# A change to a kernel

A Trainium2 kernel in raw Bass. Each change is traced through the code before it is run; then its result is given, and at the end why.

## The inputs

From the reference program:

~~~python
kernel_name = 'mk_flamingo_gated_d1_seqx_r4_667d55'
~~~

The reference program's inputs, by name, type and shape:

~~~text
x: float32 [8, 112, 256]
ctx_1024: float32 [8, 375, 256]
g_xattn: float32 [1]
g_ffn: float32 [1]
L0_xattn_Wq: float32 [256, 256]
L0_xattn_bq: float32 [256]
L0_xattn_Wk: float32 [256, 256]
L0_xattn_bk: float32 [256]
L0_xattn_Wv: float32 [256, 256]
L0_xattn_bv: float32 [256]
L0_xattn_Wo: float32 [256, 256]
L0_xattn_bo: float32 [256]
L0_ffn_gate_w: float32 [256, 8]
L0_ffn_gate_b: float32 [8]
L0_ffn_sw1: float32 [1, 256, 512]
L0_ffn_sb1: float32 [1, 512]
L0_ffn_sw2: float32 [1, 256, 256]
L0_ffn_sb2: float32 [1, 256]
L0_ffn_rw1: float32 [8, 256, 512]
L0_ffn_rb1: float32 [8, 512]
L0_ffn_rw2: float32 [8, 256, 256]
L0_ffn_rb2: float32 [8, 256]
~~~

## The kernel

This version passes the check below. Parts that the changes do not touch are left out, as marked.

~~~python
# ... lines 1 to 6 stand in the diff
ACT = mybir.ActivationFunctionType
AX = mybir.AxisListType
B, S, D = 8, 112, 256
HEADS, HD = 16, 16
KC = D // 128
TOK = B * S
HALF = TOK // 2
G = 4
NG = HEADS // G
E = 9
ER = 8
F = 256
PIECES = 3
PW = 512
# ... lines 21 to 29 stand in the diff
        def sem(name):
            return ctx.enter_context(nc.semaphore(name))
        x_sb = sb("x_sb", [S, B, D])
        w_hi = sb("w_hi", [128, E * PIECES * PW], F32R)
        w_lo = sb("w_lo", [128, E * PIECES * PW], F32R)
        ident = sb("ident", [128, 128])
        ones_r = sb("ones_r", [128, 128], F32R)
        gate_cols = sb("gate_cols", [128, 2])
        tanh_gate = sb("tanh_gate", [128, 2])
# ... lines 39 to 68 left out
        early = att.enter_context(ExitStack())
        xhat = sb("xhat", [S, B, D], scope=early)
        early.close()
# ... lines 72 to 101 stand in the diff
        sc_ps = [grid(bank[n], S, G, S) for n in (0, 1)]
        pT_ps = [grid(bank[n], S, G, S) for n in (2, 3)]
        oT_ps = grid(bank[4], 128, KC, S)
# ... lines 105 to 113 stand in the diff
        s_ctx = [sem(f"ctx_in{n}") for n in range(2)]
        s_raw = [sem(f"raw_in{j}") for j in range(PIECES)]
# ... lines 116 to 122 stand in the diff
        s_q, s_qt = sem("q_projected"), sem("qT_ready")
        s_tg = sem("tanh_gate_ready")
        s_qn = sem("q_now_ready")
        s_vp = sem("v_pad_ready")
        s_kd = [sem(f"k_diag_in{g}") for g in range(NG)]
        s_sc, s_mk, s_sh, s_ex, s_sum = (
            sem("scores_ready"), sem("scores_masked"), sem("scores_shifted"),
            sem("probs_ready"), sem("sums_ready"))
        s_pt, s_pts, s_pv = sem("probs_transposed"), sem("pT_ready"), sem("pv_done")
        s_rs, s_re, s_rt, s_rts = (
            sem("rsum_ready"), sem("rexp_ready"), sem("rsum_transposed"), sem("rT_ready"))
# ... lines 134 to 147 stand in the diff
            return slice(HD * (h % 8), HD * (h % 8) + HD)
        @block.sync
        def _(sp):
# ... lines 151 to 153 left out
            sp.dma_start(bqk_sb[:, :, :], bqk).then_inc(s_small, 16)
            sp.dma_start(bvo_sb[:, :, :], bvo.partition_broadcast(S)).then_inc(s_small, 16)
# ... lines 156 to 173 left out
            with sp.Fori(0, B // 2 - 1) as p:
                for j in range(PIECES):
                    load_weights(2 * p + 1, j)
                for g in range(NG):
                    sp.wait_ge(s_sc, NG * (2 * p + 1) + g + 1)
                    load_keys(p + 1, g)
                    if g:
                        load_weights(2 * p + 2, g - 1)
            for e in (B - 1, B):
                for j in range(PIECES):
# ... lines 184 to 199 stand in the diff
            nc.gpsimd.memset(ident[:, :], 0.0).then_inc(s_const, 1)
            nc.gpsimd.memset(mask[:, :], 0.0).then_inc(s_const, 1)
            pool.wait_ge(s_const, 2)
            nc.gpsimd.affine_select(out=ident[:, :], in_=ident[:, :], compare_op=ALU.not_equal, fill=1.0,
                                    base=0, pattern=[[-1, 128]], channel_multiplier=1).then_inc(s_const, 1)
            nc.gpsimd.affine_select(out=mask[:, :], in_=mask[:, :], compare_op=ALU.is_ge, fill=NEG,
                                    base=0, pattern=[[-1, S]], channel_multiplier=1).then_inc(s_const, 1)
            nc.gpsimd.memset(k_diag[:, :, :, :, :], 0.0).then_inc(s_zero, 1)
            nc.gpsimd.memset(v_pad[:, :, :, :, :], 0.0).then_inc(s_const, 1)
            nc.gpsimd.memset(ones_r[:, :].bitcast(F32), 1.0).then_inc(s_const, 1)
            def split(e, j):
                    at = bass.ds(PW * (PIECES * e + j), PW)
                    pool.wait_ge(s_whi, PIECES * e + j + 1)
                    nc.gpsimd.tensor_tensor(w_lo[:, at], raw[:, j, :], w_hi[:, at], ALU.subtract)\
                        .then_inc(s_wlo, 1)
            def shift(b, g):
                pool.wait_ge(s_mk, NG * b + g + 1)
# ... lines 217 to 222 stand in the diff
                    if g:
                        split(b, g - 1)
            for j in range(PIECES):
# ... lines 226 to 237 stand in the diff
                for k in range(KC):
                    last = nc.tensor.matmul(ps[:, 0:HALF], w[:, k, m * 128:(m + 1) * 128],
# ... lines 240 to 346 left out
            for n in range(2):
                for b in range(4 * n, 4 * n + 4):
                    pe.wait_ge(s_xh, B + b + 1)
                    for k in range(KC):
                        mm = nc.tensor.transpose(bank[2 * n + k][:, (b % 4) * S:(b % 4 + 1) * S],
                                                 x2n[:, b, k * 128:(k + 1) * 128], ident[0:S, 0:S])
# ... lines 353 to 411 stand in the diff
            for n in range(2):
                act.dma_start(ctxT_sb[:, :, n * HALF:(n + 1) * HALF], ctxT[:, :, n * HALF:(n + 1) * HALF])\
# ... lines 414 to 416 left out
            for n in range(2):
                for m in range(KC):
                    t = 2 * n + m
                    act.wait_ge(s_k, t + 1)
                    nc.scalar.activation(kT[:, m, n * HALF:(n + 1) * HALF], bank[t][:, 0:HALF], ACT.Identity,
                                         bias=bqk_sb[:, 1, m:m + 1]).then_inc(s_kt, 1)
# ... lines 423 to 465 left out
            def attend(i, now=True, before=True, more=True, first=False, second=False):
# ... lines 467 to 480 left out
                    act.wait_ge(s_pv, NG * i)
                if now:
# ... lines 483 to 489 stand in the diff
            with act.Fori(2, B - 1) as i:
                attend(i)
            attend(B - 1, more=False)
            attend(B, now=False, more=False)
# ... lines 494 to 527 stand in the diff
                for b in range(B):
                    if times == 0:
                        if b % (B // 2) == 0:
                            dve.wait_ge(s_x[b // (B // 2)], 16)
                        nc.vector.bn_stats(stats[:, b, :], src[:, b, :]).then_inc(s_st, 1)
# ... lines 533 to 600 left out
            dve.wait_ge(s_const, 4)
            attend(0, before=False, last=False, first=True)
            attend(1, last=False, second=True)
            with dve.Fori(2, B) as i:
                attend(i)
# ... lines 606 to 623 stand in the diff
                ins.then_inc(s_chain, 1)
# ... lines 625 to 631 stand in the diff
            step(nc.vector.tensor_reduce(gsum[:, :], pg[:, :, :], AX.X, ALU.max))
            nc.vector.tensor_tensor(pg[:, :, :], pg[:, :, :], over_e(gsum[:, :]), ALU.subtract).then_inc(s_gexp, 1)
# ... lines 634 to 637 left out
            for n in range(2):
# ... lines 639 to 643 left out
                step(nc.vector.tensor_reduce(first[:, :], eq[:, :, :], AX.X, ALU.min))
                step(nc.vector.tensor_tensor(hot[:, n, :, :], eq[:, :, :], over_e(first[:, :]), ALU.is_equal))
# ... lines 646 to 689 stand in the diff
    import concourse.bacc as bacc
    from concourse.bass_utils import run_bass_kernel_spmd
# ... lines 692 to 698 left out
    ctx = a["ctx_1024"][:, :S, :].transpose(2, 0, 1).reshape(D, TOK)
    arrays = {
# ... lines 701 to 705 left out
        "bvo": np.stack([a["L0_xattn_bv"], a["L0_xattn_bo"]]),
        "gates": np.concatenate([a["g_xattn"], a["g_ffn"]]),
# ... lines 708 to 715 stand in the diff
    out = nc.dram_tensor("out", (B, S, D), F32, kind="ExternalOutput").ap()
    block_kernel(nc, *aps, out)
    r = run_bass_kernel_spmd(nc, [{f"in_{n}": v for n, v in arrays.items()}], core_ids=[0])
    return r.results[0]["out"]
~~~

## The check

Each version is built for the chip and then run in the instruction-level simulator with its race detector on. The run must end, and the outputs must be finite and agree with the reference within bounds. A version can fail by a data race, a semaphore race, a deadlock, NaN or inf, wrong values, a read of memory that it has not written, or a refusal by the build. The simulator fills memory that was never written with NaN and refuses most reads of bytes that still belong to an earlier tile.

## Change 1, to the kernel above

~~~diff
--- before.py
+++ after.py
@@ -1,6 +1,9 @@
 from contextlib import ExitStack
 import concourse.bass as bass
 from concourse import mybir
+BF16 = mybir.dt.bfloat16
+I32 = mybir.dt.int32
+U32 = mybir.dt.uint32
 F32 = mybir.dt.float32
 F32R = mybir.dt.float32r
 ALU = mybir.AluOpType
@@ -21,9 +24,12 @@
 EPS = 1e-5
 NEG = -1e30
 LEAST = -3e38
-BIAS_ROWS = E * 2 * F // 128
-BIAS2_ROWS = E * D // 128
-def block_kernel(nc, x, ctxT, wqT, wkT, wvT, woT, bqk, bvo, gates, gate_w, gate_b, w_all, b_all, out):
+PART = 128
+TOP = 2
+NT = TOP * TOK // PART + ER - 1
+NV = 4
+def block_kernel(nc, x, ctxT, wqT, wkT, wvT, woT, bqk, bvo, gates, gate_w, gate_b, w_all, b_routed,
+                 b1_shared, b2_shared, out):
     with ExitStack() as ctx:
         def sb(name, shape, dt=F32, scope=ctx):
             return scope.enter_context(nc.sbuf_tensor(name, shape, dt))
@@ -72,30 +78,87 @@
         probs = sb("probs", [S, NG, G, S], scope=att)
         att.close()
         x2n = sb("x2n", [S, B, D])
-        x2T = sb("x2T", [128, KC, TOK])
-        x2T_hi = sb("x2T_hi", [128, KC, TOK], F32R)
-        x2T_lo = sb("x2T_lo", [128, KC, TOK], F32R)
         gw_sb = sb("gw_sb", [128, KC, ER])
         gb_sb = sb("gb_sb", [S, ER])
-        b_rows = sb("b_rows", [BIAS_ROWS + BIAS2_ROWS, 128])
-        b_rows_hi = sb("b_rows_hi", [BIAS_ROWS + BIAS2_ROWS, 128], F32R)
-        b_rows_lo = sb("b_rows_lo", [BIAS_ROWS + BIAS2_ROWS, 128], F32R)
-        bias = sb("bias", [128, E * (2 * F + D)], F32R)
+        b1s = sb("b1s", [128, 2 * KC])
+        b1s_half = sb("b1s_half", [128, KC])
+        b2s = sb("b2s", [S, D])
+        bias = sb("bias", [128, 2 * F + D], F32R)
         pg = sb("pg", [S, B, ER])
         pg2 = sb("pg2", [S, B, ER])
-        top = sb("top", [S, 2, B])
+        top = sb("top", [S, TOP, B])
         gsum = sb("gsum", [S, B])
         eq = sb("eq", [S, B, ER])
         first = sb("first", [S, B])
-        hot = sb("hot", [S, 2, B, ER])
+        hot = sb("hot", [S, TOP, B, ER])
+        both = sb("both", [S, 2 * B, ER], BF16)
         iota8 = sb("iota8", [S, B, ER])
-        cw = sb("cw", [S, B, E])
-        acc = sb("acc", [S, B, D])
-        th = sb("th", [S, 2, F])
-        ug = sb("ug", [S, 2, F])
-        gg = sb("gg", [S, 2, F])
-        gT_hi = sb("gT_hi", [128, 2, 2, S], F32R)
-        gT_lo = sb("gT_lo", [128, 2, 2, S], F32R)
+        before = sb("before", [S, S], BF16)
+        ones_b = sb("ones_b", [S, 128], BF16)
+        iota_j = sb("iota_j", [128, ER, 7])
+        less = sb("less", [128, ER, ER])
+        iota_t = sb("iota_t", [128, NT, ER])
+        iota_tok = sb("iota_tok", [S, NT])
+        iota_p = sb("iota_p", [S, PART])
+        row8 = sb("row8", [128, 1])
+        dump = sb("dump", [128, 1])
+        cnt_gt = sb("cnt_gt", [128, ER, 7])
+        tiles = sb("tiles", [128, ER])
+        t_less = sb("t_less", [128, ER, ER])
+        tile0 = sb("tile0", [128, ER])
+        tile_e = sb("tile_e", [128, NT])
+        tile_ei = sb("tile_ei", [1, NT + 1], I32)
+        e_hot = sb("e_hot", [128, NT + 1], F32R)
+        slots = sb("slots", [S, B, ER])
+        slot = sb("slot", [S, TOP * B])
+        slot_ti = sb("slot_ti", [S, TOP * B], I32)
+        slot_t = sb("slot_t", [S, TOP * B])
+        slot_p = sb("slot_p", [S, TOP * B])
+        vals = sb("vals", [S, TOP * B, NV])
+        top_hi = sb("top_hi", [S, TOP * B], F32R)
+        slot_w = sb("slot_w", [128, NT + 1])
+        late = sb("late", [128, NT])
+        empty = sb("empty", [128, NT])
+        smap = sb("smap", [128, NV, NT])
+        tok_i = sb("tok_i", [128, NT + 1], U32)
+        row_i = sb("row_i", [128, NT + 1], U32)
+        match = ctx.enter_context(ExitStack())
+        eq_t = sb("eq_t", [S, TOP * B, NT], scope=match)
+        t_ge = sb("t_ge", [128, NT, ER], scope=match)
+        match.close()
+        xg = sb("xg", [128, 2, D])
+        sel = sb("sel", [128, 2, 1], F32R)
+        gT_hi = sb("gT_hi", [128, 2, 2, 128], F32R)
+        gT_lo = sb("gT_lo", [128, 2, 2, 128], F32R)
+        ye = sb("ye", [128, 2, D])
+        split_b = ctx.enter_context(ExitStack())
+        b_raw = sb("b_raw", [ER, 2 * F + D], scope=split_b)
+        b_hi = sb("b_hi", [ER, 2 * F + D], F32R, scope=split_b)
+        b_lo = sb("b_lo", [ER, 2 * F + D], F32R, scope=split_b)
+        slot_e = sb("slot_e", [S, TOP, B, ER], scope=split_b)
+        split_b.close()
+        xT_hi = sb("xT_hi", [128, 2, KC, 128], F32R)
+        xT_lo = sb("xT_lo", [128, 2, KC, 128], F32R)
+        th = sb("th", [128, 2, F])
+        ug = sb("ug", [128, 2, F])
+        gg = sb("gg", [128, 2, F])
+        acc = x2n
+        route = ctx.enter_context(ExitStack())
+        x2T = sb("x2T", [128, KC, TOK], scope=route)
+        x2T_hi = sb("x2T_hi", [128, KC, TOK], F32R, scope=route)
+        x2T_lo = sb("x2T_lo", [128, KC, TOK], F32R, scope=route)
+        g_sh = x2T
+        gs_hi = sb("gs_hi", [128, KC, TOK], F32R, scope=route)
+        gs_lo = sb("gs_lo", [128, KC, TOK], F32R, scope=route)
+        a_sh = sb("a_sh", [128, HALF], scope=route)
+        u_sh = sb("u_sh", [128, HALF], scope=route)
+        b_sh = sb("b_sh", [128, HALF], scope=route)
+        slot_hot = sb("slot_hot", [S, TOP * B, PART], F32R, scope=route)
+        tile_val = sb("tile_val", [S, TOP * B, NV, NT], F32R, scope=route)
+        route.close()
+        y_back = sb("y_back", [S, TOP, B, D])
+        x_rows = nc.dram_tensor("x_rows", [TOK, D], F32, kind="Internal").ap()
+        y_rows = nc.dram_tensor("y_rows", [TOP * TOK + PART, D], F32, kind="Internal").ap()
         bank = [ctx.enter_context(nc.psum_tensor(f"bank{n}", [128, 512], F32)) for n in range(8)]
         def grid(t, p, n, w):
             return t[0:p, 0:n * w].rearrange("p (n w) -> p n w", n=n)
@@ -105,9 +168,13 @@
         rT_ps = grid(bank[5], 128, KC, S)
         y_ps = bank[6][0:S, 0:D]
         h_ps = [bank[n] for n in (0, 1)]
-        gT_ps = [grid(bank[n], 128, 2, S) for n in (2, 3)]
+        xt_ps = [grid(bank[n], 128, KC, 128) for n in (2, 3)]
+        gt_ps = [grid(bank[n], 128, 2, 128) for n in (6, 7)]
         ye_ps = [bank[n] for n in (4, 5)]
         lg_ps = grid(bank[6], S, B, ER)
+        pos_ps = grid(bank[4], S, B, ER)
+        cnt_ps = bank[5][:, 0:ER]
+        map_ps = grid(bank[7], 128, NV, NT)
         s_wk, s_wv, s_wq, s_small, s_b, s_wo = (
             sem(n) for n in ("wk_in", "wv_in", "wq_in", "small_in", "biases_in", "wo_in"))
         s_x = [sem(f"x_in{n}") for n in range(2)]
@@ -116,7 +183,7 @@
         s_const, s_zero = sem("consts_ready"), sem("zeros_ready")
         s_k, s_kt = sem("k_projected"), sem("kT_ready")
         s_v, s_vs = sem("v_projected"), sem("v_ready")
-        s_st2, s_x2hi = sem("meanvars_ready"), sem("x2T_hi_ready")
+        s_st2 = sem("meanvars_ready")
         s_st, s_stats, s_std, s_rstd, s_xh = (
             sem("stats_ready"), sem("meanvar_ready"), sem("std_ready"), sem("rstd_ready"), sem("xhat_ready"))
         s_xt, s_xts = sem("xhat_transposed"), sem("xhatT_ready")
@@ -134,14 +201,29 @@
         s_on, s_y, s_yb, s_x2 = sem("oT_ready"), sem("y_projected"), sem("y_biased"), sem("x2_ready")
         s_whi, s_wlo = sem("w_hi_ready"), sem("w_lo_ready")
         s_brow, s_bias = sem("bias_rows_split"), sem("bias_in")
+        s_fc = sem("expert_consts_ready")
+        s_x2hi, s_x2t32 = sem("x2T_hi_ready"), sem("x2T_ready")
+        s_xr, s_hot, s_pos, s_cnt = sem("x_rows_stored"), sem("hot_ready"), sem("pos_ready"), sem("counts_ready")
+        s_te, s_eh = sem("tile_experts_ready"), sem("e_hot_ready")
+        s_tv, s_map, s_idx = sem("tile_val_ready"), sem("map_ready"), sem("slot_rows_ready")
+        s_us, s_tha, s_aa, s_bb, s_pu = (
+            sem("shared_up"), sem("shared_tanh"), sem("shared_a"), sem("shared_b"), sem("shared_u"))
+        s_gs, s_gsh, s_gsl, s_ys, s_yse = (
+            sem("shared_g"), sem("shared_g_hi"), sem("shared_g_lo"), sem("shared_y"), sem("shared_y_out"))
+        s_xg = [sem(f"x_gathered{n}") for n in range(2)]
+        s_yw = [sem(f"y_scattered{n}") for n in range(2)]
+        s_xtp, s_xth, s_xtl, s_sel = (
+            sem("xg_transposed"), sem("xT_hi_ready"), sem("xT_lo_ready"), sem("sel_ready"))
+        s_xs, s_rsum = sem("shared_added"), sem("routed_summed")
+        s_yback = [sem(f"y_back_in{b}") for b in range(B)]
         s_gl = sem("gate_in")
         s_chain = sem("router_step")
-        s_x2t, s_x2ts, s_x2lo = sem("x2n_transposed"), sem("x2T_ready"), sem("x2T_lo_ready")
-        s_lg, s_cw = sem("logits_ready"), sem("weights_ready")
+        s_x2t, s_x2lo = sem("x2n_transposed"), sem("x2T_lo_ready")
+        s_lg = sem("logits_ready")
         s_gexp = sem("gate_exp_ready")
-        s_h, s_th, s_ug, s_gg, s_gt, s_gth, s_gtl, s_ye, s_acc = (
+        s_h, s_th, s_ug, s_gg, s_gt, s_gth, s_gtl, s_ye, s_yo = (
             sem("h_ready"), sem("tanh_ready"), sem("u_ready"), sem("g_ready"), sem("g_transposed"),
-            sem("gT_hi_ready"), sem("gT_lo_ready"), sem("ye_ready"), sem("acc_ready"))
+            sem("gT_hi_ready"), sem("gT_lo_ready"), sem("ye_ready"), sem("ye_weighted"))
         s_fin, s_out = sem("out_ready"), sem("out_stored")
         block = ctx.enter_context(nc.Block())
         def head_rows(h):
@@ -184,16 +266,29 @@
                     load_weights(e, j)
             sp.wait_ge(s_x2, B)
             sp.wait_ge(s_wlo, PIECES * E)
-            sp.dma_start(b_rows[:, :], b_all).then_inc(s_b, 16)
             sp.dma_start(gw_sb[:, :, :], gate_w).then_inc(s_gl, 16)
             sp.dma_start(gb_sb[:, :], gate_b.partition_broadcast(S)).then_inc(s_gl, 16)
+            sp.dma_start(b_raw[:, :], b_routed).then_inc(s_b, 16)
+            sp.dma_start(b1s[:, :], b1_shared).then_inc(s_b, 16)
+            sp.dma_start(b2s[:, :], b2_shared.partition_broadcast(S)).then_inc(s_b, 16)
+            for n in range(2):
+                half = slice(n * B // 2, (n + 1) * B // 2)
+                sp.wait_ge(s_xh, B + (n + 1) * B // 2)
+                sp.dma_start(x_rows.rearrange("(b s) d -> s b d", s=S)[:, half, :], x2n[:, half, :])\
+                    .then_inc(s_xr, 16)
             sp.wait_ge(s_brow, 2)
-            sp.wait_ge(s_zero, 2)
-            sp.dma_start(bias[0:1, :].bitcast(F32), b_rows_hi[:, :].bitcast(F32)).then_inc(s_bias, 16)
-            sp.dma_start(bias[1:2, :].bitcast(F32), b_rows_lo[:, :].bitcast(F32)).then_inc(s_bias, 16)
+            sp.wait_ge(s_fc, 1)
+            sp.dma_start(bias[0:ER, :].bitcast(F32), b_hi[:, :].bitcast(F32)).then_inc(s_bias, 16)
+            sp.dma_start(bias[ER:2 * ER, :].bitcast(F32), b_lo[:, :].bitcast(F32)).then_inc(s_bias, 16)
+            for n in range(2):
+                sp.wait_ge(s_yw[n], 16 * ((NT + 1 - n) // 2))
+            for b in range(B):
+                sp.dma_start(y_back[:, :, b, :],
+                             y_rows[0:TOP * TOK, :].rearrange("(k b s) d -> s k b d", k=TOP, s=S)[:, :, b, :])\
+                    .then_inc(s_yback[b], 16)
             for b in range(B):
                 sp.wait_ge(s_fin, b + 1)
-                sp.dma_start(out[b], x2n[:, b, :]).then_inc(s_out, 16)
+                sp.dma_start(out[b], acc[:, b, :]).then_inc(s_out, 16)
             sp.wait_ge(s_out, 16 * B)
         @block.gpsimd
         def _(pool):
@@ -217,6 +312,11 @@
                 nc.gpsimd.tensor_tensor(sc_sb[:, g % 2, :, :], sc_sb[:, g % 2, :, :],
                                         rowmax[:, g % 2, :].unsqueeze(2).to_broadcast([S, G, S]), ALU.subtract)\
                     .then_inc(s_sh, 1)
+            def shared_low(t):
+                m, at = t % 2, slice(t // 2 * HALF, (t // 2 + 1) * HALF)
+                pool.wait_ge(s_gsh, t + 1)
+                nc.gpsimd.tensor_tensor(gs_lo[:, m, at], g_sh[:, m, at], gs_hi[:, m, at], ALU.subtract)\
+                    .then_inc(s_gsl, 1)
             with pool.Fori(0, B) as b:
                 for g in range(NG):
                     shift(b, g)
@@ -226,12 +326,63 @@
                 split(E - 1, j)
             pool.wait_ge(s_wlo, PIECES * E)
             pool.wait_ge(s_x2, B)
-            nc.gpsimd.memset(bias[:, :].bitcast(F32), 0.0).then_inc(s_zero, 1)
-            nc.gpsimd.iota(iota8[:, :, :], pattern=[[0, B], [1, ER]], base=0, channel_multiplier=0,
-                           allow_small_or_imprecise_dtypes=True).then_inc(s_const, 1)
-            nc.gpsimd.memset(acc[:, :, :], 0.0).then_inc(s_const, 1)
-            nc.gpsimd.memset(cw[:, :, ER:E], 1.0).then_inc(s_const, 1)
-        N_CONST_ATT, N_CONST = 6, 9
+            nc.gpsimd.memset(bias[:, :].bitcast(F32), 0.0).then_inc(s_fc, 1)
+            small = dict(allow_small_or_imprecise_dtypes=True)
+            nc.gpsimd.iota(iota8[:, :, :], pattern=[[0, B], [1, ER]], base=0, channel_multiplier=0, **small)
+            nc.gpsimd.iota(iota_j[:, :, :], pattern=[[0, ER], [PART, 7]], base=0, channel_multiplier=0, **small)
+            nc.gpsimd.iota(iota_t[:, :, :], pattern=[[1, NT], [0, ER]], base=0, channel_multiplier=0, **small)
+            nc.gpsimd.iota(iota_tok[:, :], pattern=[[1, NT]], base=0, channel_multiplier=0, **small)
+            nc.gpsimd.iota(iota_p[:, :], pattern=[[1, PART]], base=0, channel_multiplier=0, **small)
+            nc.gpsimd.iota(row8[:, :], pattern=[[0, 1]], base=0, channel_multiplier=1, **small).then_inc(s_fc, 1)
+            nc.gpsimd.iota(dump[:, :], pattern=[[0, 1]], base=-TOP * TOK, channel_multiplier=-1, **small)
+            nc.gpsimd.iota(vals[:, :, 1], pattern=[[S, TOP * B]], base=0, channel_multiplier=1, **small)
+            nc.gpsimd.memset(vals[:, :, 0], 1.0)
+            nc.gpsimd.memset(ones_b[:, :], 1.0)
+            nc.gpsimd.memset(both[:, 0:B, :], 0.0)
+            nc.gpsimd.memset(before[:, :], 1.0)
+            nc.gpsimd.memset(less[:, :, :], 1.0).then_inc(s_fc, 1)
+            pool.wait_ge(s_fc, 3)
+            nc.gpsimd.affine_select(out=before[:, :], in_=before[:, :], compare_op=ALU.is_gt, fill=0.0,
+                                    base=0, pattern=[[1, S]], channel_multiplier=-1)
+            nc.gpsimd.affine_select(out=less[:, :, :], in_=less[:, :, :], compare_op=ALU.is_gt, fill=0.0,
+                                    base=0, pattern=[[1, ER], [-1, ER]], channel_multiplier=0).then_inc(s_fc, 1)
+            for n in range(2):
+                for k in range(KC):
+                    at = slice(n * HALF, (n + 1) * HALF)
+                    pool.wait_ge(s_x2t32, 2 * n + k + 1)
+                    pool.wait_ge(s_x2hi, 2 * n + k + 1)
+                    nc.gpsimd.tensor_tensor(x2T_lo[:, k, at], x2T[:, k, at], x2T_hi[:, k, at], ALU.subtract)\
+                        .then_inc(s_x2lo, 1)
+            for n in range(2):
+                for m in range(KC):
+                    t = 2 * n + m
+                    at = slice(n * HALF, (n + 1) * HALF)
+                    pool.wait_ge(s_aa, t + 1)
+                    nc.gpsimd.tensor_tensor(u_sh[:, :], u_sh[:, :], a_sh[:, :], ALU.mult).then_inc(s_pu, 1)
+                    pool.wait_ge(s_bb, t + 1)
+                    pool.wait_ge(s_pu, t + 1)
+                    nc.gpsimd.tensor_tensor(g_sh[:, m, at], u_sh[:, :], b_sh[:, :], ALU.mult).then_inc(s_gs, 1)
+                    if t:
+                        shared_low(t - 1)
+            shared_low(3)
+            def gather(t):
+                if t >= 2:
+                    pool.wait_ge(s_xtp, t - 1)
+                nc.gpsimd.indirect_dma_start(
+                    xg[:, t % 2, :], None, x_rows, bass.IndirectOffsetOnAxis(ap=tok_i[:, t:t + 1], axis=0),
+                    bounds_check=TOK - 1).then_inc(s_xg[t % 2], 16)
+            def scatter(t):
+                pool.wait_ge(s_yo, t + 1)
+                nc.gpsimd.indirect_dma_start(
+                    y_rows, bass.IndirectOffsetOnAxis(ap=row_i[:, t:t + 1], axis=0), ye[:, t % 2, :], None,
+                    bounds_check=TOP * TOK + PART - 1).then_inc(s_yw[t % 2], 16)
+            pool.wait_ge(s_idx, 1)
+            pool.wait_ge(s_xr, 32)
+            for t in range(NT + 4):
+                if t >= 4:
+                    scatter(t - 4)
+                if t < NT:
+                    gather(t)
         @block.tensor
         def _(pe):
             def project(ps, w, rhs, m, n):
@@ -353,59 +504,124 @@
                 mm.then_inc(s_x2t, 1)
             pe.wait_ge(s_gl, 32)
             for b in range(B):
-                pe.wait_ge(s_x2ts, KC * (b // 4 + 1))
+                pe.wait_ge(s_x2t32, KC * (b // 4 + 1))
                 for k in range(KC):
                     mm = nc.tensor.matmul(lg_ps[:, b, :], x2T[:, k, b * S:(b + 1) * S], gw_sb[:, k, :],
                                           start=(k == 0), stop=(k == KC - 1))
             mm.then_inc(s_lg, 1)
-            def split_product(ps, parts_hi, parts_lo, col, width, bias_at):
-                nc.tensor.matmul(ps, ones_r[:, 0:S], bias[:, bass.ds(bias_at, width)], start=True, stop=False)
+            SHARED = (E - 1) * PIECES * PW
+            def shared_up(n):
+                for m in range(KC):
+                    for half in range(2):
+                        if n == 0:
+                            pe.wait_ge(s_x2hi, 4)
+                        else:
+                            pe.wait_ge(s_bb if half else s_aa, m + 1)
+                        for k in range(KC):
+                            at = SHARED + k * PW + half * F + m * 128
+                            terms = ((w_hi, x2T_hi), (w_hi, x2T_lo), (w_lo, x2T_hi))
+                            for i, (w, xt) in enumerate(terms):
+                                mm = nc.tensor.matmul(bank[2 * m + half][:, 0:HALF], w[:, at:at + 128],
+                                                      xt[:, k, n * HALF:(n + 1) * HALF],
+                                                      start=(k == 0 and i == 0), stop=(k == KC - 1 and i == 2))
+                        mm.then_inc(s_us, 1)
+            pe.wait_ge(s_wlo, PIECES * E)
+            pe.wait_ge(s_x2lo, 4)
+            shared_up(0)
+            pe.wait_ge(s_fc, 4)
+            pe.wait_ge(s_hot, 1)
+            nc.tensor.matmul(pos_ps, before[:, :], both[:, B:, :], start=True, stop=False)
+            for back in range(1, B):
+                mm = nc.tensor.matmul(pos_ps, ones_b[:, 0:S], both[:, B - back:2 * B - back, :],
+                                      start=False, stop=(back == B - 1))
+            mm.then_inc(s_pos, 1)
+            for b in range(B):
+                mm = nc.tensor.matmul(cnt_ps, ones_b[:, :], both[:, B + b, :], start=(b == 0), stop=(b == B - 1))
+            mm.then_inc(s_cnt, 1)
+            shared_up(1)
+            pe.wait_ge(s_tv, 2)
+            for kb in range(TOP * B):
+                mm = nc.tensor.matmul(map_ps, slot_hot[:, kb, :], tile_val[:, kb, :, :],
+                                      start=(kb == 0), stop=(kb == TOP * B - 1))
+            mm.then_inc(s_map, 1)
+            pe.wait_ge(s_te, 1)
+            for p in range(B // 2):
+                pe.wait_ge(s_gsl, 2 * (p // 2 + 1))
+                if p >= 2:
+                    pe.wait_ge(s_yse, p - 1)
+                for b in (2 * p, 2 * p + 1):
+                    ps = ye_ps[p % 2][0:S, (b % 2) * D:(b % 2 + 1) * D]
+                    t = slice(b * S, (b + 1) * S)
+                    for k in range(KC):
+                        at = SHARED + KC * PW + k * D
+                        terms = ((gs_hi, w_hi), (gs_hi, w_lo), (gs_lo, w_hi))
+                        for i, (g, w) in enumerate(terms):
+                            mm = nc.tensor.matmul(ps, g[:, k, t], w[:, at:at + D],
+                                                  start=(k == 0 and i == 0), stop=(k == KC - 1 and i == 2))
+                mm.then_inc(s_ys, 1)
+            def split_product(ps, par, parts_hi, parts_lo, col, width, bias_at):
+                nc.tensor.matmul(ps, sel[:, par, :].to_broadcast([128, 128]), bias[:, bias_at:bias_at + width],
+                                 start=True, stop=False)
                 for k in range(KC):
                     rh = w_hi[:, bass.ds(col + k * width, width)]
                     rl = w_lo[:, bass.ds(col + k * width, width)]
-                    nc.tensor.matmul(ps, parts_hi[k], rh, start=False, stop=False)
-                    nc.tensor.matmul(ps, parts_hi[k], rl, start=False, stop=False)
-                    mm = nc.tensor.matmul(ps, parts_lo[k], rh, start=False, stop=(k == KC - 1))
+                    nc.tensor.matmul(ps, parts_hi[:, par, k, :], rh, start=False, stop=False)
+                    nc.tensor.matmul(ps, parts_hi[:, par, k, :], rl, start=False, stop=False)
+                    mm = nc.tensor.matmul(ps, parts_lo[:, par, k, :], rh, start=False, stop=(k == KC - 1))
                 return mm
-            def up(e, b, first):
-                if not (first and b < 2):
-                    pe.wait_ge(s_gg, B * e + b - 1)
-                t = slice(b * S, (b + 1) * S)
-                split_product(h_ps[b % 2][0:S, :], [x2T_hi[:, k, t] for k in range(KC)],
-                              [x2T_lo[:, k, t] for k in range(KC)],
-                              e * (PIECES * PW), 2 * F, e * (2 * F)).then_inc(s_h, 1)
-            def turn_g(e, b, first):
-                pe.wait_ge(s_gg, B * e + b + 1)
-                if not (first and b < 2):
-                    pe.wait_ge(s_gtl, B * e + b - 1)
+            def turn_x(t, par, first):
+                pe.wait_ge(s_xg[par], (t // 2 + 1) * 16)
+                if not first:
+                    pe.wait_ge(s_xtl, t - 1)
+                for k in range(KC):
+                    mm = nc.tensor.transpose(xt_ps[par][:, k, :], xg[:, par, k * 128:(k + 1) * 128], ident[:, :])
+                mm.then_inc(s_xtp, 1)
+            def up(t, par, col, first):
+                pe.wait_ge(s_xtl, t + 1)
+                pe.wait_ge(s_sel, t + 1)
+                if not first:
+                    pe.wait_ge(s_gg, t - 1)
+                split_product(h_ps[par][:, :], par, xT_hi, xT_lo, col, 2 * F, 0).then_inc(s_h, 1)
+            def turn_g(t, par, first):
+                pe.wait_ge(s_gg, t + 1)
+                if not first:
+                    pe.wait_ge(s_gtl, t - 1)
                 for k in range(2):
-                    mm = nc.tensor.transpose(gT_ps[b % 2][:, k, :], gg[:, b % 2, k * 128:(k + 1) * 128],
-                                             ident[0:S, 0:S])
+                    mm = nc.tensor.transpose(gt_ps[par][:, k, :], gg[:, par, k * 128:(k + 1) * 128], ident[:, :])
                 mm.then_inc(s_gt, 1)
-            def down(e, b, first):
-                pe.wait_ge(s_gtl, B * e + b + 1)
-                if not (first and b < 2):
-                    pe.wait_ge(s_acc, B * e + b - 1)
-                split_product(ye_ps[b % 2][0:S, 0:D], [gT_hi[:, b % 2, k, :] for k in range(2)],
-                              [gT_lo[:, b % 2, k, :] for k in range(2)],
-                              e * (PIECES * PW) + 2 * PW, D, E * 2 * F + e * D).then_inc(s_ye, 1)
-            def expert(e, first):
-                for b in range(B):
-                    up(e, b, first)
-                    if not first or b >= 1:
-                        turn_g(*((e, b - 1) if b >= 1 else (e - 1, B - 1)), first)
-                    if not first or b >= 2:
-                        down(*((e, b - 2) if b >= 2 else (e - 1, B - 2 + b)), first)
-            pe.wait_ge(s_wlo, PIECES * E)
+            def down(t, par, col, first):
+                pe.wait_ge(s_gtl, t + 1)
+                if not first:
+                    pe.wait_ge(s_yo, t - 1)
+                split_product(ye_ps[par][:, 0:D], par, gT_hi, gT_lo, col + 2 * PW, D, 2 * F).then_inc(s_ye, 1)
+            def column(t):
+                e = pe.value_load(tile_ei[0:1, bass.ds(t, 1)], min_val=0, max_val=ER - 1)
+                return e * (PIECES * PW)
+            def tile_step(t, par, first=False, second=False, third=False, more=True):
+                col = column(t)
+                up(t, par, col, first or second)
+                if more:
+                    turn_x(t + 1, 1 - par, first)
+                if not first:
+                    turn_g(t - 1, 1 - par, second or third)
+                if not (first or second):
+                    down(t - 2, par, column(t - 2), third)
             pe.wait_ge(s_bias, 32)
-            pe.wait_ge(s_x2lo, 4)
-            pe.wait_ge(s_const, N_CONST)
-            expert(0, True)
-            with pe.Fori(1, E) as e:
-                expert(e, False)
-            turn_g(E - 1, B - 1, False)
-            down(E - 1, B - 2, False)
-            down(E - 1, B - 1, False)
+            pe.wait_ge(s_yse, B // 2)
+            pe.wait_ge(s_te, 2)
+            pe.wait_ge(s_idx, 1)
+            turn_x(0, 0, True)
+            tile_step(0, 0, first=True)
+            tile_step(1, 1, second=True)
+            tile_step(2, 0, third=True)
+            tile_step(3, 1)
+            with pe.Fori(4, NT - 1, 2) as t:
+                tile_step(t, 0)
+                tile_step(t + 1, 1)
+            tile_step(NT - 1, 0, more=False)
+            turn_g(NT - 1, 0, False)
+            down(NT - 2, 1, column(NT - 2), False)
+            down(NT - 1, 0, column(NT - 1), False)
         @block.scalar
         def _(act):
             act.dma_start(wk_sb[:, :, :], wkT).then_inc(s_wk, 16)
@@ -483,7 +699,7 @@
                     take_values(i)
             act.wait_ge(s_qt, 2 * KC)
             act.wait_ge(s_vs, B // 2)
-            act.wait_ge(s_const, N_CONST_ATT)
+            act.wait_ge(s_const, 6)
             take_queries(0)
             attend(0, before=False, first=True)
             attend(1, second=True)
@@ -494,34 +710,80 @@
             nc.scalar.preload_act_table(ACT.Sqrt)
             act.wait_ge(s_stats, 2)
             nc.scalar.activation(std[:, :], std[:, :], ACT.Sqrt).then_inc(s_std, 1)
+            nc.scalar.preload_act_table(ACT.Exp)
             for n in range(2):
                 act.wait_ge(s_x2t, n + 1)
                 for k in range(KC):
-                    nc.scalar.activation(x2T[:, k, n * HALF:(n + 1) * HALF], bank[2 * n + k][:, 0:HALF],
-                                         ACT.Copy).then_inc(s_x2ts, 1)
+                    src, at = bank[2 * n + k][:, 0:HALF], slice(n * HALF, (n + 1) * HALF)
+                    nc.scalar.activation(x2T[:, k, at], src, ACT.Copy).then_inc(s_x2t32, 1)
+                for k in range(KC):
+                    src, at = bank[2 * n + k][:, 0:HALF], slice(n * HALF, (n + 1) * HALF)
+                    nc.scalar.activation(x2T_hi[:, k, at], src, ACT.Copy).then_inc(s_x2hi, 1)
+            act.wait_ge(s_b, 48)
+            nc.scalar.activation(b1s_half[:, :], b1s[:, 0:KC], ACT.Copy, scale=0.5).then_inc(s_tha, 1)
             act.wait_ge(s_gexp, 1)
             nc.scalar.activation(pg[:, :, :], pg[:, :, :], ACT.Exp).then_inc(s_gexp, 1)
-            def tile(e, b, skip_first, up=True, before=True):
-                if up:
-                    act.wait_ge(s_h, B * e + b + 1)
-                    if not (skip_first and b < 2):
-                        act.wait_ge(s_ug, B * e + b - 1)
-                    nc.scalar.activation(th[:, b % 2, :], h_ps[b % 2][0:S, 0:F], ACT.Tanh, scale=0.5)\
-                        .then_inc(s_th, 1)
-            def take_g(e, b, skip_first):
-                act.wait_ge(s_gt, B * e + b + 1)
-                if not (skip_first and b < 2):
-                    act.wait_ge(s_ye, B * e + b - 1)
-                nc.scalar.activation(gT_hi[:, b % 2, :, :], gT_ps[b % 2], ACT.Copy).then_inc(s_gth, 1)
-            def expert(e, first):
-                for b in range(B):
-                    tile(e, b, first)
-                    if not first or b >= 1:
-                        take_g(*((e, b - 1) if b >= 1 else (e - 1, B - 1)), first)
-            expert(0, True)
-            with act.Fori(1, E) as e:
-                expert(e, False)
-            take_g(E - 1, B - 1, False)
+            act.wait_ge(s_tha, 1)
+            for t in range(4):
+                m, at = t % 2, slice(t // 2 * HALF, (t // 2 + 1) * HALF)
+                act.wait_ge(s_us, 2 * t + 1)
+                if t:
+                    act.wait_ge(s_gs, t)
+                nc.scalar.activation(b_sh[:, :], bank[2 * m][:, 0:HALF], ACT.Tanh, bias=b1s_half[:, m:m + 1],
+                                     scale=0.5).then_inc(s_tha, 1)
+                nc.scalar.activation(a_sh[:, :], bank[2 * m][:, 0:HALF], ACT.Identity, bias=b1s_half[:, m:m + 1],
+                                     scale=0.5)
+                act.wait_ge(s_tha, t + 2)
+                nc.scalar.activation(u_sh[:, :], b_sh[:, :], ACT.Copy, bias=1.0).then_inc(s_aa, 1)
+                act.wait_ge(s_us, 2 * t + 2)
+                act.wait_ge(s_aa, t + 1)
+                nc.scalar.activation(b_sh[:, :], bank[2 * m + 1][:, 0:HALF], ACT.Identity,
+                                     bias=b1s[:, KC + m:KC + m + 1]).then_inc(s_bb, 1)
+                act.wait_ge(s_gs, t + 1)
+                nc.scalar.activation(gs_hi[:, m, at], g_sh[:, m, at], ACT.Copy).then_inc(s_gsh, 1)
+            def take_x(t, par, first):
+                act.wait_ge(s_xtp, t + 1)
+                if not first:
+                    act.wait_ge(s_h, t - 1)
+                nc.scalar.activation(xT_hi[:, par, :, :], xt_ps[par], ACT.Copy).then_inc(s_xth, 1)
+            def tanh_a(t, par, first):
+                act.wait_ge(s_h, t + 1)
+                if not first:
+                    act.wait_ge(s_ug, t - 1)
+                nc.scalar.activation(th[:, par, :], h_ps[par][:, 0:F], ACT.Tanh, scale=0.5).then_inc(s_th, 1)
+            def take_g(t, par, first):
+                act.wait_ge(s_gt, t + 1)
+                if not first:
+                    act.wait_ge(s_ye, t - 1)
+                nc.scalar.activation(gT_hi[:, par, :, :], gt_ps[par], ACT.Copy).then_inc(s_gth, 1)
+            def weigh(t, par, first):
+                act.wait_ge(s_ye, t + 1)
+                if not first:
+                    act.wait_ge(s_yw[par], (t // 2) * 16)
+                nc.scalar.activation(ye[:, par, :], ye_ps[par][:, 0:D], ACT.Copy, scale=slot_w[:, bass.ds(t, 1)])\
+                    .then_inc(s_yo, 1)
+            def tile_step(t, par, first=False, second=False, third=False, fourth=False, more=True, now=True):
+                if now:
+                    if more:
+                        take_x(t + 1, 1 - par, first)
+                    tanh_a(t, par, first or second)
+                if not first:
+                    take_g(t - 1, 1 - par, second or third)
+                if not (first or second):
+                    weigh(t - 2, par, third or fourth)
+            act.wait_ge(s_idx, 1)
+            act.wait_ge(s_bias, 32)
+            take_x(0, 0, True)
+            tile_step(0, 0, first=True)
+            tile_step(1, 1, second=True)
+            tile_step(2, 0, third=True)
+            tile_step(3, 1, fourth=True)
+            with act.Fori(4, NT - 1, 2) as t:
+                tile_step(t, 0)
+                tile_step(t + 1, 1)
+            tile_step(NT - 1, 0, more=False)
+            tile_step(NT, 1, now=False)
+            weigh(NT - 1, 0, False)
         @block.vector
         def _(dve):
             def norm(src, dst, times):
@@ -606,18 +868,10 @@
             attend(B, now=False)
             residual(B - 1)
             norm(x_sb, x2n, 1)
-            dve.wait_ge(s_b, 16)
-            nc.vector.tensor_copy(b_rows_hi[:, :], b_rows[:, :]).then_inc(s_brow, 1)
+            dve.wait_ge(s_b, 48)
+            nc.vector.tensor_copy(b_hi[:, :], b_raw[:, :]).then_inc(s_brow, 1)
             dve.wait_ge(s_brow, 1)
-            nc.vector.tensor_tensor(b_rows_lo[:, :], b_rows[:, :], b_rows_hi[:, :], ALU.subtract).then_inc(s_brow, 1)
-            for n in range(2):
-                for k in range(KC):
-                    at = slice(n * HALF, (n + 1) * HALF)
-                    dve.wait_ge(s_x2ts, 2 * n + k + 1)
-                    nc.vector.tensor_copy(x2T_hi[:, k, at], x2T[:, k, at]).then_inc(s_x2hi, 1)
-                    dve.wait_ge(s_x2hi, 2 * n + k + 1)
-                    nc.vector.tensor_tensor(x2T_lo[:, k, at], x2T[:, k, at], x2T_hi[:, k, at], ALU.subtract)\
-                        .then_inc(s_x2lo, 1)
+            nc.vector.tensor_tensor(b_lo[:, :], b_raw[:, :], b_hi[:, :], ALU.subtract).then_inc(s_brow, 1)
             steps = [0]
             def step(ins):
                 steps[0] += 1
@@ -625,7 +879,7 @@
                 dve.wait_ge(s_chain, steps[0])
             def over_e(t):
                 return t.unsqueeze(2).to_broadcast([S, B, ER])
-            dve.wait_ge(s_const, N_CONST)
+            dve.wait_ge(s_fc, 4)
             dve.wait_ge(s_gl, 32)
             dve.wait_ge(s_lg, 1)
             step(nc.vector.tensor_tensor(pg[:, :, :], lg_ps, gb_sb[:, :].unsqueeze(1).to_broadcast([S, B, ER]), ALU.add))
@@ -646,44 +900,107 @@
                 if n == 0:
                     step(nc.vector.scalar_tensor_tensor(out=pg2[:, :, :], in0=hot[:, 0, :, :], scalar=-4.0,
                                                         in1=pg[:, :, :], op0=ALU.mult, op1=ALU.add))
-            step(nc.vector.tensor_tensor(eq[:, :, :], hot[:, 0, :, :], over_e(top[:, 0, :]), ALU.mult))
-            step(nc.vector.tensor_tensor(pg2[:, :, :], hot[:, 1, :, :], over_e(top[:, 1, :]), ALU.mult))
-            step(nc.vector.tensor_tensor(cw[:, :, 0:ER], eq[:, :, :], pg2[:, :, :], ALU.add))
-            def gate(e, b, first):
-                h = h_ps[b % 2]
-                dve.wait_ge(s_th, B * e + b + 1)
-                nc.vector.scalar_tensor_tensor(out=ug[:, b % 2, :], in0=th[:, b % 2, :], scalar=1.0,
-                                               in1=h[0:S, 0:F], op0=ALU.add, op1=ALU.mult).then_inc(s_ug, 1)
-                dve.wait_ge(s_ug, B * e + b + 1)
-                if not (first and b < 2):
-                    dve.wait_ge(s_gt, B * e + b - 1)
-                nc.vector.scalar_tensor_tensor(out=gg[:, b % 2, :], in0=ug[:, b % 2, :], scalar=0.5,
-                                               in1=h[0:S, F:2 * F], op0=ALU.mult, op1=ALU.mult).then_inc(s_gg, 1)
-            def take_low(e, b):
-                dve.wait_ge(s_gth, B * e + b + 1)
-                nc.vector.tensor_tensor(gT_lo[:, b % 2, :, :], gT_ps[b % 2], gT_hi[:, b % 2, :, :], ALU.subtract)\
+            dve.wait_ge(s_fc, 4)
+            nc.vector.tensor_tensor(both[:, B:, :], hot[:, 0, :, :], hot[:, 1, :, :], ALU.add).then_inc(s_hot, 1)
+            KB = TOP * B
+            top16 = top[:, :, :].rearrange("p k b -> p (k b)")
+            step(nc.vector.tensor_copy(top_hi[:, :], top16))
+            nc.vector.tensor_copy(vals[:, :, 2], top_hi[:, :].bitcast(F32))
+            nc.vector.tensor_tensor(vals[:, :, 3], top16, top_hi[:, :].bitcast(F32), ALU.subtract)
+            step(nc.vector.tensor_scalar(late[:, 0:1], row8[:, :], ER - 0.5, -float(ER), ALU.is_ge, ALU.mult))
+            step(nc.vector.tensor_tensor(row8[:, :], row8[:, :], late[:, 0:1], ALU.add))
+            dve.wait_ge(s_cnt, 1)
+            step(nc.vector.tensor_tensor(cnt_gt[:, :, :], iota_j[:, :, :],
+                                         cnt_ps.unsqueeze(2).to_broadcast([128, ER, 7]), ALU.is_lt))
+            step(nc.vector.tensor_reduce(tiles[:, :], cnt_gt[:, :, :], AX.X, ALU.add))
+            step(nc.vector.tensor_tensor(t_less[:, :, :], less[:, :, :],
+                                         tiles[:, :].unsqueeze(1).to_broadcast([128, ER, ER]), ALU.mult))
+            step(nc.vector.tensor_reduce(tile0[:, :], t_less[:, :, :], AX.X, ALU.add))
+            dve.wait_ge(s_pos, 1)
+            step(nc.vector.scalar_tensor_tensor(out=slots[:, :, :],
+                                                in0=tile0[0:S, :].unsqueeze(1).to_broadcast([S, B, ER]),
+                                                scalar=float(PART), in1=pos_ps, op0=ALU.mult, op1=ALU.add))
+            for k in range(TOP):
+                last = nc.vector.tensor_tensor(slot_e[:, k, :, :], hot[:, k, :, :], slots[:, :, :], ALU.mult)
+            step(last)
+            step(nc.vector.tensor_reduce(slot[:, :], slot_e[:, :, :, :].rearrange("p k b e -> p (k b) e"), AX.X, ALU.add))
+            step(nc.vector.tensor_scalar(slot_ti[:, :], slot[:, :], PART / 2 - 0.5, 1.0 / PART, ALU.subtract, ALU.mult))
+            step(nc.vector.tensor_copy(slot_t[:, :], slot_ti[:, :]))
+            step(nc.vector.scalar_tensor_tensor(out=slot_p[:, :], in0=slot_t[:, :], scalar=-float(PART),
+                                                in1=slot[:, :], op0=ALU.mult, op1=ALU.add))
+            step(nc.vector.tensor_tensor(eq_t[:, :, :], iota_tok[:, :].unsqueeze(1).to_broadcast([S, KB, NT]),
+                                         slot_t[:, :].unsqueeze(2).to_broadcast([S, KB, NT]), ALU.is_equal))
+            nc.vector.tensor_tensor(tile_val[:, :, :, :], eq_t[:, :, :].unsqueeze(2).to_broadcast([S, KB, NV, NT]),
+                                    vals[:, :, :].unsqueeze(3).to_broadcast([S, KB, NV, NT]), ALU.mult).then_inc(s_tv, 1)
+            nc.vector.tensor_tensor(slot_hot[:, :, :], iota_p[:, :].unsqueeze(1).to_broadcast([S, KB, PART]),
+                                    slot_p[:, :].unsqueeze(2).to_broadcast([S, KB, PART]), ALU.is_equal).then_inc(s_tv, 1)
+            step(nc.vector.tensor_tensor(t_ge[:, :, :], iota_t[:, :, :],
+                                         tile0[:, :].unsqueeze(1).to_broadcast([128, NT, ER]), ALU.is_ge))
+            step(nc.vector.tensor_reduce(tile_e[:, :], t_ge[:, :, :], AX.X, ALU.add))
+            step(nc.vector.tensor_scalar(tile_e[:, :], tile_e[:, :], -1.0, None, ALU.add))
+            nc.vector.tensor_copy(tile_ei[0:1, 0:NT], tile_e[0:1, :]).then_inc(s_te, 1)
+            nc.vector.tensor_scalar(e_hot[:, 0:NT], tile_e[:, :], row8[:, 0:1], None, ALU.is_equal).then_inc(s_te, 1)
+            dve.wait_ge(s_map, 1)
+            step(nc.vector.tensor_copy(smap[:, :, :], map_ps))
+            nc.vector.tensor_tensor(slot_w[:, 0:NT], smap[:, 2, :], smap[:, 3, :], ALU.add)
+            nc.vector.tensor_scalar(late[:, :], smap[:, 1, :], TOK - 0.5, -float(TOK), ALU.is_ge, ALU.mult)
+            step(nc.vector.tensor_scalar(empty[:, :], smap[:, 0, :], 1.0, dump[:, 0:1], ALU.subtract, ALU.mult))
+            nc.vector.tensor_tensor(tok_i[:, 0:NT], late[:, :], smap[:, 1, :], ALU.add)
+            nc.vector.tensor_tensor(row_i[:, 0:NT], empty[:, :], smap[:, 1, :], ALU.add).then_inc(s_idx, 1)
+            for p in range(B // 2):
+                dve.wait_ge(s_ys, p + 1)
+                nc.vector.tensor_tensor(acc[:, 2 * p:2 * p + 2, :], grid(ye_ps[p % 2], S, 2, D),
+                                        b2s[:, :].unsqueeze(1).to_broadcast([S, 2, D]), ALU.add).then_inc(s_yse, 1)
+            def add_shared(b):
+                dve.wait_ge(s_yse, b // 2 + 1)
+                nc.vector.scalar_tensor_tensor(out=x_sb[:, b, :], in0=acc[:, b, :], scalar=tanh_gate[0:S, 1:2],
+                                               in1=x_sb[:, b, :], op0=ALU.mult, op1=ALU.add).then_inc(s_xs, 1)
+            def take_x(t, par, first):
+                if not first:
+                    dve.wait_ge(s_ye, t - 1)
+                nc.vector.tensor_copy(sel[:, par, :], e_hot[:, bass.ds(t, 1)]).then_inc(s_sel, 1)
+                dve.wait_ge(s_xth, t + 1)
+                nc.vector.tensor_tensor(xT_lo[:, par, :, :], xt_ps[par], xT_hi[:, par, :, :], ALU.subtract)\
+                    .then_inc(s_xtl, 1)
+            def gate(t, par, first):
+                dve.wait_ge(s_th, t + 1)
+                nc.vector.scalar_tensor_tensor(out=ug[:, par, :], in0=th[:, par, :], scalar=1.0,
+                                               in1=h_ps[par][:, 0:F], op0=ALU.add, op1=ALU.mult).then_inc(s_ug, 1)
+                dve.wait_ge(s_ug, t + 1)
+                if not first:
+                    dve.wait_ge(s_gt, t - 1)
+                nc.vector.scalar_tensor_tensor(out=gg[:, par, :], in0=ug[:, par, :], scalar=0.5,
+                                               in1=h_ps[par][:, F:2 * F], op0=ALU.mult, op1=ALU.mult).then_inc(s_gg, 1)
+            def take_g(t, par):
+                dve.wait_ge(s_gth, t + 1)
+                nc.vector.tensor_tensor(gT_lo[:, par, :, :], gt_ps[par], gT_hi[:, par, :, :], ALU.subtract)\
                     .then_inc(s_gtl, 1)
-            def collect(e, b):
-                dve.wait_ge(s_ye, B * e + b + 1)
-                nc.vector.scalar_tensor_tensor(out=acc[:, b, :], in0=ye_ps[b % 2][0:S, 0:D],
-                                               scalar=cw[:, b, bass.ds(e, 1)], in1=acc[:, b, :],
-                                               op0=ALU.mult, op1=ALU.add).then_inc(s_acc, 1)
-            def expert(e, first):
-                for b in range(B):
-                    gate(e, b, first)
-                    if not first or b >= 1:
-                        take_low(*((e, b - 1) if b >= 1 else (e - 1, B - 1)))
-                    if not first or b >= 2:
-                        collect(*((e, b - 2) if b >= 2 else (e - 1, B - 2 + b)))
-            expert(0, True)
-            with dve.Fori(1, E) as e:
-                expert(e, False)
-            take_low(E - 1, B - 1)
-            collect(E - 1, B - 2)
-            collect(E - 1, B - 1)
-            dve.wait_ge(s_acc, B * E)
+            def tile_step(t, par, first=False, second=False, more=True):
+                if more:
+                    take_x(t + 1, 1 - par, first)
+                gate(t, par, first or second)
+                if not first:
+                    take_g(t - 1, 1 - par)
+            dve.wait_ge(s_bias, 32)
+            take_x(0, 0, True)
+            tile_step(0, 0, first=True)
+            tile_step(1, 1, second=True)
             for b in range(B):
-                nc.vector.scalar_tensor_tensor(out=x2n[:, b, :], in0=acc[:, b, :], scalar=tanh_gate[0:S, 1:2],
+                add_shared(b)
+            tile_step(2, 0)
+            tile_step(3, 1)
+            with dve.Fori(4, NT - 1, 2) as t:
+                tile_step(t, 0)
+                tile_step(t + 1, 1)
+            tile_step(NT - 1, 0, more=False)
+            take_g(NT - 1, 0)
+            dve.wait_ge(s_xs, B)
+            for b in range(B):
+                dve.wait_ge(s_yback[b], 16)
+                nc.vector.tensor_tensor(acc[:, b, :], y_back[:, 0, b, :], y_back[:, 1, b, :], ALU.add)\
+                    .then_inc(s_rsum, 1)
+                dve.wait_ge(s_rsum, b + 1)
+                nc.vector.scalar_tensor_tensor(out=acc[:, b, :], in0=acc[:, b, :], scalar=tanh_gate[0:S, 1:2],
                                                in1=x_sb[:, b, :], op0=ALU.mult, op1=ALU.add).then_inc(s_fin, 1)
 def kernel(**inputs):
     import numpy as np
@@ -708,8 +1025,9 @@
         "gate_w": rows(a["L0_ffn_gate_w"]),
         "gate_b": a["L0_ffn_gate_b"],
         "w_all": np.ascontiguousarray(np.concatenate([w1, w2], axis=1).reshape(E * PIECES, 128, PW)),
-        "b_all": np.concatenate([a["L0_ffn_rb1"].ravel(), a["L0_ffn_sb1"].ravel(),
-                                 a["L0_ffn_rb2"].ravel(), a["L0_ffn_sb2"].ravel()]).reshape(-1, 128),
+        "b_routed": np.ascontiguousarray(np.concatenate([a["L0_ffn_rb1"], a["L0_ffn_rb2"]], axis=1)),
+        "b1_shared": np.ascontiguousarray(a["L0_ffn_sb1"].reshape(2 * KC, 128).T),
+        "b2_shared": a["L0_ffn_sb2"].reshape(D),
     }
     nc = bacc.Bacc("TRN2", target_bir_lowering=False, num_devices=1)
     aps = [nc.dram_tensor(f"in_{n}", v.shape, F32, kind="ExternalInput").ap() for n, v in arrays.items()]
~~~

### Trace

1. The diff, hunk by hunk.
 - Header: new dtypes, `PART=128`, `TOP=2`, `NT = 2*896//128 + 7 = 21`, `NV=4`. The bias inputs are split in three.
 - Buffers: routing tables, and `xg`, `sel`, `gT_*`, `ye`, `xT_*`, `th/ug/gg`. Scopes `match`, `split_b` and `route` are overlaid by later buffers. `acc = x2n`, `g_sh = x2T`, DRAM `x_rows` and `y_rows`.
 - PSUM views: `xt_ps` banks 2,3; `gt_ps` 6,7; `ye_ps` 4,5; `h_ps` 0,1; `pos_ps` 4; `cnt_ps` 5; `map_ps` 7.
 - Semaphores for routing, shared expert, gather, scatter and read-back.
 - SP: bias loads, the `x_rows` store, `y_back`, stores from `acc`.
 - Pool: constants, x2T low parts, shared products, gathers and scatters.
 - PE: shared expert, positions, counts, map, then a tile pipeline `turn_x/up/turn_g/down`.
 - ACT: the copies, tanh, and `weigh`. DVE: routing arithmetic, `take_x/gate/take_g`, final sum. Host: matching arrays.

2. Overlays. `eq_t` (16*21*4 = 1344 bytes) and `t_ge` (672) lie under `xg` (2048). The first gather follows `pool.wait_ge(s_idx, 1)`, which DVE raises after its last use of both. `b_raw/b_hi/b_lo/slot_e` lie under `xT_*`, `th`, `ug` and `gg`; ACT and DVE wait `s_bias` 32 before writing these, and DVE consumed `slot_e` earlier. `y_back` lies over `x2T`, `x2T_hi` and the start of `x2T_lo`, and is loaded only after every scatter. These close.

3. Shared expert. Does Pool write `g_sh` over `x2T` while PE still reads logits? PE issues the logits before `shared_up`, and the Trainium skill's TensorE page says matmuls complete in program order, so `s_us` implies the logits are done; `s_aa` then reaches Pool. Pool's own reads of `x2T` are behind `s_x2lo` 4, awaited by PE. For t=0, `s_tha` goes 1 then 2, matching `t + 2`; `s_aa` 1, `s_pu` 1, `s_bb` 1, `s_gs` 1. ACT at t=1 waits `s_gs` 1 before reusing `b_sh`, `a_sh` and `u_sh`. At t=3 the values are 5, 4, 4, 4, 4. Closed.

4. Routing numbers. Is 21 tiles enough? Eight counts totalling 1792 give at most floor((1792+8*127)/128) = 21 tiles. `tile0` sums `tiles[j]` for j<i. `slot_ti` takes (128k+r-63.5)/128, within 0.5 of k, giving k when conversion rounds to nearest. Empty slots obtain row 1792+p, at most 1919, inside `y_rows`. `tile_e` ends at most 7. The spare column of `e_hot` and `tile_ei` is never indexed: the last index used is 20. Closed arithmetically.

5. PSUM reuse. Bank 4 goes from `pos_ps` to `ye_ps` only after `s_te` 1, raised after DVE read positions. Bank 7 goes from `map_ps` to `gt_ps` after PE waits `s_idx`. Banks 0 to 3 are free once `s_yse` is 4, since that follows all the shared low parts. Closed.

6. `acc = x2n`. SP reads `x2n` in the store to `x_rows` raising `s_xr`, and DVE writes `acc[:, 2 * p:2 * p + 2, :]` after `dve.wait_ge(s_ys, p + 1)`. Does any wait join them? `s_xr` is awaited only by Pool, after `shared_low(3)`, and leads to the gathers. `s_ys` comes from PE behind `s_gsl`, which Pool raises before that wait. DVE's `s_bias` wait comes after the write. No printed line orders this pair. The store is issued much earlier in time, so an actual overlap is unlikely, but the ordering gap stays open.

7. Gather and scatter. `gather(t)` for t>=2 waits `s_xtp` t-1, so `turn_x(t-2)` has left the slot. Scatter waits `s_yo`. Two scatters of consecutive tiles with empty slots can name the same spare rows, and no wait on `s_yw` orders the second DMA after the first; the skill's DMA page says a shared queue does not order completion. That suspicion applies only if scatters are reached.

8. The tile pipeline, PE side. `up(t)` begins with `pe.wait_ge(s_xtl, t + 1)` and `pe.wait_ge(s_sel, t + 1)`. Inside `tile_step` the order is `up(t)`, `turn_x(t + 1)`, `turn_g(t - 1)`, `down(t - 2)`. Only `down` raises `s_ye`. First trips:
 - step 0: `up(0)`, `turn_x(1)`.
 - step 1: `up(1)`, `turn_x(2)`, `turn_g(0)`.
 - step 2: `up(2)`, `turn_x(3)`, `turn_g(1)`, `down(0)`.

9. The same pipeline, DVE side. `take_x(0, 0, True)` raises `s_sel` and `s_xtl` to 1. Step 0, with `first=True`, calls `take_x(1, 1, True)`, raising both to 2, then `gate(0)`. Step 1 is `tile_step(1, 1, second=True)`, whose `first` is False, and calls `take_x(2, 0, False)`. Its opening line is `dve.wait_ge(s_ye, t - 1)`, that is `s_ye >= 1`. This protects `sel[:, 0, :]`, which tile 0 uses in both `up` and `down`.

10. Can `s_ye` reach 1? It needs `down(0)`, the last part of PE step 2. Before it on PE stands `up(2)`, waiting `s_xtl >= 3` and `s_sel >= 3`. Both third increments come from the remainder of DVE's `take_x(2)`, after its wait for `s_ye >= 1`. Each engine waits for the other in program order. The wait is on the issuing engine itself, so neither can step past it. ACT can finish `take_x(2)` and `tanh_a(1)`, but raises neither `s_sel`, `s_xtl` nor `s_ye`. Pool only gathers until `s_yo` rises. The cycle holds with any data or timing.

11. Middle and last trips, for completeness. For t=10 DVE would need `s_ye >= 9`, hence `down(8)`, placed behind `up(10)` on PE, which needs `s_sel >= 11`. For t=20 it is `s_ye >= 19` against `down(18)`, again behind `up(20)`. The same cycle appears in every trip, so no initial credit removes it.

12. Forecast. The scatter question is not reached. The unordered `x2n` read of step 6 is a real gap lying earlier in time, but whether it is met depends on overlap and on how the detector judges it. The PE/DVE cycle at tile 2 is met on every schedule, before any output is stored. The likeliest first failure is the hang.

Verdict before the run: it deadlocks (chance of passing: 3 in 100).

### Result

The version failed with a data race.

~~~text
RaceCondition: Single-core race (core 0)
WRITE(x2n) without proper synchronization with prior op READ(x2n) that updates x_rows_stored to 16, but this WRITE only waited on x_rows_stored >= 0. The prior op is SDMA packets on HWDGE queue of SP (qSPDynamicHW) engines 0,1,2,3,4,5,6,7,8,9,10,11,12,13,14,15 (#104 on engine 0).
Prior Instruction I-300 :  SP DMACopy wait:S[xhat_ready]>=12 out=[dt.float32@x_rows_set:[[256, 112], [28672, 4], [1, 256]]] in=[dt.float32@x2n_set:[[2048, 112], [256, 4], [1, 256]]] queue=qSPDynamicHW mode=Copy oob_is_err=True cce_op=AluOpType.bypass single_packet=False ant_dge_precooked=True  update:S[x_rows_stored]+=16
Current Instruction I-2628 : DVE TensorTensor wait:S[shared_y]>=1 out=[dt.float32@x2n_set:[[2048, 112], [1, 512]]] in=[dt.float32@bank4_set:[[512, 112], [1, 512]], dt.float32@b2s_set:[[256, 112], [0, 2], [1, 256]]] op=AluOpType.add  update:S[shared_y_out]++1
~~~

## Trying a fix

Step 6 found it: I-2628 writes `x2n` as `acc` after `s_ys` 1, while I-300 may be reading it; `s_xr` must reach 32. Missing DMA ordering also touches step 7's scatters. The cycle of steps 9 and 10 would follow: `up` and `down` need separate `sel` slots.

~~~diff
--- before.py
+++ after.py
@@ -128,5 +128,5 @@
         match.close()
         xg = sb("xg", [128, 2, D])
-        sel = sb("sel", [128, 2, 1], F32R)
+        sel = sb("sel", [128, 4, 1], F32R)
         gT_hi = sb("gT_hi", [128, 2, 2, 128], F32R)
         gT_lo = sb("gT_lo", [128, 2, 2, 128], F32R)
@@ -374,4 +374,6 @@
             def scatter(t):
                 pool.wait_ge(s_yo, t + 1)
+                if t:
+                    pool.wait_ge(s_yw[(t - 1) % 2], 16 * ((t + 1) // 2))
                 nc.gpsimd.indirect_dma_start(
                     y_rows, bass.IndirectOffsetOnAxis(ap=row_i[:, t:t + 1], axis=0), ye[:, t % 2, :], None,
@@ -561,5 +563,6 @@
                 mm.then_inc(s_ys, 1)
             def split_product(ps, par, parts_hi, parts_lo, col, width, bias_at):
-                nc.tensor.matmul(ps, sel[:, par, :].to_broadcast([128, 128]), bias[:, bias_at:bias_at + width],
+                slot_at = par + (2 if bias_at else 0)
+                nc.tensor.matmul(ps, sel[:, slot_at, :].to_broadcast([128, 128]), bias[:, bias_at:bias_at + width],
                                  start=True, stop=False)
                 for k in range(KC):
@@ -948,4 +951,5 @@
             nc.vector.tensor_tensor(tok_i[:, 0:NT], late[:, :], smap[:, 1, :], ALU.add)
             nc.vector.tensor_tensor(row_i[:, 0:NT], empty[:, :], smap[:, 1, :], ALU.add).then_inc(s_idx, 1)
+            dve.wait_ge(s_xr, 32)
             for p in range(B // 2):
                 dve.wait_ge(s_ys, p + 1)
@@ -958,5 +962,5 @@
             def take_x(t, par, first):
                 if not first:
-                    dve.wait_ge(s_ye, t - 1)
+                    dve.wait_ge(s_h, t - 1)
                 nc.vector.tensor_copy(sel[:, par, :], e_hot[:, bass.ds(t, 1)]).then_inc(s_sel, 1)
                 dve.wait_ge(s_xth, t + 1)
@@ -974,4 +978,5 @@
             def take_g(t, par):
                 dve.wait_ge(s_gth, t + 1)
+                nc.vector.tensor_copy(sel[:, par + 2, :], e_hot[:, bass.ds(t, 1)])
                 nc.vector.tensor_tensor(gT_lo[:, par, :, :], gt_ps[par], gT_hi[:, par, :, :], ALU.subtract)\
                     .then_inc(s_gtl, 1)
~~~

Both `x_rows` stores finish before DVE overwrites `x2n`. `up` uses `sel` slots 0 and 1, freed by `s_h`; `down` uses 2 and 3, freed through ACT's `s_ye` wait and `s_gth`, and published by `s_gtl`. This breaks the cycle. Consecutive scatters now wait for each other. The cost is 8 bytes per partition and 21 extra small copies. Numerical faults in the tile pipeline, which has never run, remain the main risk. Chance of passing: 70 in 100.

The patched version passed the check.

The run confirms the combined patch in the simulator; it was not run on a chip. The race is cured by real order. The `sel` split and the scatter wait were not tested alone. The split, together with the wait on `s_h`, breaks a cycle that follows from the printed waits; no run shows that the scatter wait is needed. The scatter wait asks for more than the spare rows need: it stands even where the rows of consecutive scatters are disjoint.

## Why change 1 failed

The Trainium skill's DMA page gives the deciding rule: only the full completion count, not an intermediate value, shows that a DMA has finished, so a compute engine's write over the DMA's source must be ordered after that count where, as here, no other wait or drain covers the DMA. Before the change, `acc` was a buffer of its own. In the printed lines no DMA read `x2n` until the `out[b]` stores, each of which waits for `s_fin` after DVE's final write of that batch.

On a chip the hazard is real, since nothing holds the write back: a late store would put overwritten rows into `x_rows`, which the gathers then read. The store is issued long before the write, so bad data is unlikely there; not run.

The trace in hindsight. Step 6 found the exact pair and the missing order; step 12 went wrong in setting it aside: "whether it is met depends on overlap and on how the detector judges it". The check's text lists a data race as a failure, and the message judges the pair by semaphore waits, not by overlap in time. The `acc` write also stands before `take_x(0, 0, True)` in DVE's program, so DVE meets it before the wait that hangs.

The cycle of steps 8 to 11 does follow from the printed waits, but no run reached it. The patched version removes it by replacing DVE's wait on `s_ye` with one on `s_h` and giving `down` its own `sel` slots; its run ended. The last clause of step 11, "no initial credit removes it", is false: with one extra count on `s_ye`, `take_x(t)` would wait only for `down(t - 3)`, which stands before `up(t)` on PE, and the cycle would be gone. That would not be a cure, since `down(t - 2)` would then read tile t's value in the shared `sel` slot.

Step 7's suspicion was left undecided. Consecutive scatters alternate between the two `s_yw` semaphores and can name the same spare rows, with no wait on `s_yw` in the failing version to order one after the one just before it. The patched version orders them, but no run shows whether the check would have refused them.

To carry over. When a change reuses a buffer, under an alias such as `acc = x2n` or otherwise, follow each DMA that may still read or write it to a wait on its completion semaphore that reaches the compute engine that writes it next. Where an engine meets an unordered access before the wait on which it would hang, expect the check to report the race first.
